# A change to a kernel

A Trainium2 kernel in raw Bass for eight cores. Each change is traced through the code before it is run; then its result is given, and at the end why.

## The inputs

From the reference program:

~~~python
kernel_name = 'mk_seq_postln_d1_jaxref_2048_7a1d29'
def setup_inputs(seed: int = 0):
    np.random.seed(seed)
    _w = jnp.asarray
    def _L0_attn_setup():
        import jax, jax.numpy as jnp
        import numpy as np
        B, T, D = (4, 2048, 2048)
        HS, NH, NG = (128, 16, 4)
        R = NH // NG
        key = jax.random.key(seed)
        ks = jax.random.split(key, 8)
        s = 0.02
        return {'x': jax.random.normal(ks[0], (B, T, D), dtype=jnp.float32), 'WQ': jax.random.normal(ks[1], (HS * NH, D), dtype=jnp.float32) * s, 'bQ': jax.random.normal(ks[2], (HS * NH,), dtype=jnp.float32) * s, 'WK': jax.random.normal(ks[3], (HS * NG, D), dtype=jnp.float32) * s, 'bK': jax.random.normal(ks[4], (HS * NG,), dtype=jnp.float32) * s, 'WV': jax.random.normal(ks[5], (HS * NG, D), dtype=jnp.float32) * s, 'bV': jax.random.normal(ks[6], (HS * NG,), dtype=jnp.float32) * s, 'proj': jax.random.normal(ks[7], (HS * NH, D), dtype=jnp.float32) * s}
    _L0_attn_in = _L0_attn_setup()
    def _L0_ffn_setup():
        import jax, jax.numpy as jnp
        import numpy as np
        B, S, H, I = (1, 64, 2048, 6144)
        def _quantized_matmul(x, w, scale):
            wq = w.astype(jnp.float8_e4m3fn).astype(x.dtype)
            y = jnp.einsum('bsi,io->bso', x, wq)
            return y * scale
        key = jax.random.key(seed)
        ks = jax.random.split(key, 7)
        return {'x': jax.random.normal(ks[0], (B, S, H), dtype=jnp.float32), 'gate_w': jax.random.normal(ks[1], (H, I), dtype=jnp.float32) * 0.02, 'up_w': jax.random.normal(ks[2], (H, I), dtype=jnp.float32) * 0.02, 'down_w': jax.random.normal(ks[3], (I, H), dtype=jnp.float32) * 0.02, 'gate_scale': jax.random.uniform(ks[4], (I,), dtype=jnp.float32, minval=0.5, maxval=1.5), 'up_scale': jax.random.uniform(ks[5], (I,), dtype=jnp.float32, minval=0.5, maxval=1.5), 'down_scale': jax.random.uniform(ks[6], (H,), dtype=jnp.float32, minval=0.5, maxval=1.5)}
    _L0_ffn_in = _L0_ffn_setup()
    _d = {
        "L0_attn_x": _L0_attn_in["x"],
        "L0_attn_WQ": _L0_attn_in["WQ"],
        "L0_attn_bQ": _L0_attn_in["bQ"],
        "L0_attn_WK": _L0_attn_in["WK"],
        "L0_attn_bK": _L0_attn_in["bK"],
        "L0_attn_WV": _L0_attn_in["WV"],
        "L0_attn_bV": _L0_attn_in["bV"],
        "L0_attn_proj": _L0_attn_in["proj"],
        "L0_ffn_gate_w": _L0_ffn_in["gate_w"],
        "L0_ffn_up_w": _L0_ffn_in["up_w"],
        "L0_ffn_down_w": _L0_ffn_in["down_w"],
        "L0_ffn_gate_scale": _L0_ffn_in["gate_scale"],
        "L0_ffn_up_scale": _L0_ffn_in["up_scale"],
        "L0_ffn_down_scale": _L0_ffn_in["down_scale"],
    }
    _x0 = _d["L0_attn_x"]
    _d["L0_attn_x"] = jax.random.normal(jax.random.fold_in(jax.random.key(seed), 1), (4, 2048, 2048), dtype=_x0.dtype)
    del _x0
    return _d
~~~

## The kernel

This version passes the check below. Parts that the changes do not touch are left out, as marked.

~~~python
import contextlib
import numpy as np
import ml_dtypes
import concourse.bass as bass
import concourse.mybir as mybir
from concourse.bass_utils import run_bass_kernel_spmd
from concourse.alu_op_type import AluOpType
AF = mybir.ActivationFunctionType
AX = mybir.AxisListType
F32 = mybir.dt.float32
BF16 = mybir.dt.bfloat16
I32 = mybir.dt.int32
ADD, SUB, MUL, MAXOP = AluOpType.add, AluOpType.subtract, AluOpType.mult, AluOpType.max
BAND, BOR = AluOpType.bitwise_and, AluOpType.bitwise_or
INV_SQRT_HS = 0.08838834764831845
B, T, D, I = 4, 2048, 2048, 6144
DC, IC, NQ, NTOK = D // 128, I // 128, 8, 1024
NCORES = 2 * B
CHUNKS = [[0, 3, 4, 7, 8, 11, 12, 15], [1, 2, 5, 6, 9, 10, 13, 14]]
EXT = [256 * (q + 1) for q in range(NQ)]
EXPBITS, HALFBIT = 0x7F800000, 0x00400000
SHIFT = float(2 ** 20)
MAGIC_MIN = 1.5 * 2.0 ** 14
PIECES = [(k, i, p) for i in range(2) for k in "gu" for p in range(2)]
NP_EARLY = len(PIECES)
STEP_P = []
# ... lines 27 to 33 left out
NPC = len(PIECES)
assert NPC == 288
ND_AT = [sum(1 for x in PIECES[:j + 1] if x[0] == "d") for j in range(NPC)]
PIECE = {x: j for j, x in enumerate(PIECES)}
NF0 = 42
SPILL = {x: j for j, x in enumerate((i, h) for i in range(IC) for h in range(2) if h or i >= NF0)}
NX = 96
KV_FIRST = {0: 0, 1: 16, 2: 64, 3: 80}
Q_FIRST = {0: 32, 1: 48}
SQN, XFN, WRN = 6, 4, 4
def phase_of(n):
    for sc, f in KV_FIRST.items():
        if f <= n < f + DC:
            return ("kv", sc, n - f)
    for h, f in Q_FIRST.items():
        if f <= n < f + DC:
            return ("q", h, n - f)
PHASES = [(0, "kv", 0, 0), (16, "kv", 1, 8), (32, "q", 0, 16), (48, "q", 1, 20), (64, "kv", 2, 24), (80, "kv", 3, 32)]
EVICT_AFTER = {f + DC - 1 + 5: (f, kind, k, e0) for f, kind, k, e0 in PHASES if f + DC - 1 + 5 < NX}
EVICT_END = PHASES[-1]
WQ_AT = {12 + (5 * w) // 4: w for w in range(DC)}
RND_A1 = {66: 1, 67: 1, 70: 1, 71: 1, 74: 1, 75: 1, 78: 1, 79: 1}
assert sum(RND_A1.values()) == NP_EARLY
NG = [(EXT[q] + 511) // 512 for q in range(NQ)]
GW = [[min(512, EXT[q] - 512 * g) for g in range(NG[q])] for q in range(NQ)]
G0 = [sum(NG[:q]) for q in range(NQ + 1)]
SCOL = [0, 512, 1024] + [0] * (NQ - 3)
PROJ_AT = [0, 0, 2, 3, 3, 4, 4, 0]
SCORE_AT = [3, None, 4, 5, 6, 7, None, None]
TURNS = [(k, q, g) for q in range(NQ) for k, g in [("p", g) for g in range(NG[q])] + [("z", -1)]]
TURNS = [(k, q - 1 if k == "z" else q, g) for k, q, g in TURNS if k == "p" or q] + [("z", NQ - 1, -1)]
TURN = {x: j for j, x in enumerate(TURNS)}
def build_program():
    nc = bass.Bass("TRN2", target_bir_lowering=False)
    dram = lambda n, s, d, k="ExternalInput": nc.dram_tensor(n, s, d, kind=k).ap()
    x_seq_t = dram("x_seq_t", [D, T], F32)
# ... lines 70 to 72 left out
    wkt = dram("wkt", [D, 512], F32)
    wvt = dram("wvt", [D, 512], F32)
# ... lines 75 to 87 left out
    sc_d = dram("sc_d", [48, 128, 2048], BF16, k="Internal")
# ... lines 89 to 91 left out
    BASE = 16512
    def at(n, kb, s, d):
        return nc.alloc_sbuf_tensor_at(n, s, d, offset=BASE + int(kb * 1024))
    def sem(n):
        return es.enter_context(nc.semaphore(n))
    BVI = at("BVI", 0, [128, 512], F32)
    QW = [at(f"QW{p}", 2 + 4 * p, [128, 1024], F32) for p in range(4)]
    QM = [at(f"QM{p}", 18 + 4 * p, [128, 1024], F32) for p in range(2)]
    WG = [at(f"WG{p}", 26 + 8 * p, [128, 2048], BF16) for p in range(2)]
    WU = [at(f"WU{p}", 30 + 8 * p, [128, 2048], BF16) for p in range(2)]
    KH = [at(f"KH{s}", 42 + 16 * s, [128, 2048], BF16) for s in range(4)]
    KL = [at(f"KL{s}", 46 + 16 * s, [128, 2048], BF16) for s in range(4)]
    VH = [at(f"VH{s}", 50 + 16 * s, [128, 2048], BF16) for s in range(4)]
    VL = [at(f"VL{s}", 54 + 16 * s, [128, 2048], BF16) for s in range(4)]
    WKR = [at(f"WKR{i}", 58 + 4 * i, [128, 512], F32) for i in range(WRN)]
    WVR = [at(f"WVR{i}", 60 + 4 * i, [128, 512], F32) for i in range(WRN)]
    WQH = at("WQH", 74, [128, DC * 512], BF16)
    WQL = at("WQL", 90, [128, DC * 512], BF16)
    WQX = [at("WQXa", 106, [128, 2048], F32), at("WQXb", 2, [128, 2048], F32)]
    WQT = at("WQT", 114, [128, 1024], F32)
    WQR = [at(f"WQR{i}", 118 + 2 * i, [128, 512], F32) for i in range(2)]
    QZ = at("QZ", 106, [128, 8 * 2 * 4 * 128], BF16)
    WKH = at("WKH", 122, [128, DC * 512], BF16)
    WKL = at("WKL", 138, [128, DC * 512], BF16)
    WVH = at("WVH", 154, [128, DC * 512], BF16)
    WVL = at("WVL", 170, [128, DC * 512], BF16)
    SQH = [at(f"SQH{i}", 186 + 2 * i, [128, 512], BF16) for i in range(SQN)]
    SQL = [at(f"SQL{i}", 187 + 2 * i, [128, 512], BF16) for i in range(SQN)]
    XF = [at(f"XF{i}", 198 + 2 * i, [128, 512], F32) for i in range(XFN)]
    PSH = at("PSH", 122, [128, 4 * D], BF16)
    PSL = at("PSL", 138, [128, 4 * D], BF16)
# ... lines 123 to 126 left out
    ZH = at("ZH", 180, [128, 512], BF16)
    ZL = at("ZL", 181, [128, 512], BF16)
    PT = [at(f"PT{i}", 182 + 2 * i, [128, 1024], BF16) for i in range(3)]
    MSK = [at(f"MSK{i}", 188 + i, [128, 512], BF16) for i in range(2)]
    ACC = at("ACC", 190, [128, D], F32)
    PRJ = [at(f"PRJ{i}", (2, 10, 18, 198)[i], [128, D], F32) for i in range(4)]
    R = [at(f"R{i}", 154 + 8 * i, [128, D], F32) for i in range(2)]
    XNH = [at(f"XNH{i}", 170 + 8 * i, [128, D], BF16) for i in range(2)]
    XNL = [at(f"XNL{i}", 174 + 8 * i, [128, D], BF16) for i in range(2)]
    XO = [at(f"XO{i}", 190 + 8 * i, [128, D], F32) for i in range(2)]
    XT = [at(f"XT{i}", 42 + 32 * i, [128, 4, 2, DC, 128], BF16) for i in range(2)]
    GS = [at(f"GS{i}", 190 + 2 * i, [128, 512], F32) for i in range(2)]
    FF = [at(f"FF{i}", 194 + 2 * i, [128, 512], F32) for i in range(2)]
    FO = [at(f"FO{i}", 198 + 2 * i, [128, 1024], BF16) for i in range(2)]
    DO = [at(f"DO{i}", 202 + 2 * i, [128, 1024], BF16) for i in range(2)]
    F0 = [at(f"F0_{i}", 106 + 2 * i, [128, 1024], BF16) for i in range(NF0)]
    WD = [at(f"WD{i}", 2 + 4 * i, [128, 2048], BF16) for i in range(6)]
    DSC = at("DSC", 26, [128, D], F32)
    Y = [at(f"Y{i}", 42 + 8 * i, [128, D], F32) for i in range(4)]
    F0T = at("F0T", 106 + 2 * NF0, [128, 1024 * (IC - NF0)], BF16)
    F1 = [at(f"F1_{g}", (74 if g < 4 else 106) + 8 * g, [128, 4096], BF16) for g in range(12)]
    TD = [at(f"TD{i}", 202 + 2 * i, [128, 512], F32) for i in range(2)]
    small = [BASE + 206 * 1024]
    def sm(n, cols, d=F32):
        t = nc.alloc_sbuf_tensor_at(n, [128, cols], d, offset=small[0])
        small[0] += -(-cols * (2 if d == BF16 else 4) // 32) * 32
        assert small[0] <= 229344
        return t
    IDB = sm("IDB", 128, BF16)
    GSC, USC = sm("GSC", IC), sm("USC", IC)
    BQR, BQ8, BQS, BK = sm("BQR", 16), sm("BQ8", 8), sm("BQS", 4), sm("BK", 4)
    NEGM = [sm(f"NEGM{i}", 1) for i in range(2)]
    RS = [sm(f"RS{i}", 4) for i in range(2)]
    RSUM = sm("RSUM", 1)
    RR = [sm(f"RR{i}", 1) for i in range(2)]
    STATS = sm("STATS", 96)
    MV, VE, SD, R0, T1, RSTD, NMR = [sm(n, 8) for n in ("MV", "VE", "SD", "R0", "T1", "RSTD", "NMR")]
    with contextlib.ExitStack() as st:
        PSA = st.enter_context(nc.psum_tensor("PSA", [128, 2048], F32))
        PSB = st.enter_context(nc.psum_tensor("PSB", [128, 2048], F32))
    with contextlib.ExitStack() as st:
        st.enter_context(nc.psum_tensor("PSA_again", [128, 2048], F32))
        TB = [st.enter_context(nc.psum_tensor(f"TB{i}", [128, 1024], BF16)) for i in range(4)]
    bank = [PSA[:, 512 * i:512 * (i + 1)] for i in range(4)] + [PSB[:, 512 * i:512 * (i + 1)] for i in range(4)]
    s_const, s_bqs, s_bvi, s_msk = sem("const_in"), sem("bq_summed"), sem("bv_scaled"), sem("mask_in")
    s_qw = [sem(f"ffn_raw_in{p}") for p in range(4)]
    s_qv, s_qd = sem("ffn_shifted"), sem("ffn_rounded")
    s_st = [sem(f"down_rounded_out{p}") for p in range(2)]
    s_xf = [sem(f"x_in{p}") for p in range(XFN)]
    s_xh, s_xl, s_xd = sem("x_hi"), sem("x_lo"), sem("x_used")
    s_wr = [sem(f"wkv_in{p}") for p in range(WRN)]
    s_wh, s_wl = sem("wkv_hi"), sem("wkv_lo")
    s_wq = [sem(f"wq_in{p}") for p in range(2)]
    s_wqa, s_wqr, s_wqh, s_wql = sem("wq_halved"), sem("wq_reduced"), sem("wq_hi"), sem("wq_lo")
    s_bk7, s_eh, s_el = sem("bank_summed"), sem("bank_hi"), sem("bank_lo")
    s_s, s_mx, s_ex, s_rr = sem("scores"), sem("max_ready"), sem("exp_done"), sem("rowsum_ready")
    s_ph, s_t, s_ev, s_pv = sem("p_split"), sem("pz_transposed"), sem("pzt_copied"), sem("pv_matmul")
    s_z, s_zh, s_zl = sem("z_scaled"), sem("z_hi"), sem("z_lo")
    s_pj = [sem(f"proj_in{p}") for p in range(4)]
    s_pa, s_psh, s_psl = sem("proj_added"), sem("proj_hi"), sem("proj_lo")
    s_xo = [sem(f"xo_in{p}") for p in range(2)]
    s_pm, s_ra, s_var, s_sd, s_rstd = sem("out_matmul"), sem("out_added"), sem("var_ready"), sem("std_ready"), sem("rstd_ready")
    s_nh, s_n1, s_nl = sem("xn_hi"), sem("xn_done"), sem("xn_lo")
    s_xt, s_xte = sem("xn_transposed"), sem("xt_copied")
    s_x1o = [sem(f"x1_out{p}") for p in range(2)]
    s_fo = [sem(f"f_out{p}") for p in range(2)]
    s_f0 = sem("f0_in")
    s_f1 = [sem(f"f1_in{p}") for p in range(12)]
    s_gm, s_um, s_gs, s_f, s_fh, s_fl = sem("gate_matmul"), sem("up_matmul"), sem("silu_done"), sem("f_done"), sem("f_hi"), sem("f_lo")
    s_wd = [sem(f"down_in{p}") for p in range(6)]
    s_dt, s_dm, s_de = sem("down_tile_used"), sem("down_matmul"), sem("down_read")
    s_yl, s_ds = sem("y_base_in"), sem("dsc_in")
    s_v2, s_sd2, s_r2, s_yn, s_yo = sem("var2_ready"), sem("std2_ready"), sem("rstd2_ready"), sem("y_done"), sem("y_out")
    proj_add = [3 * (j // 4) + max(j % 4 - 1, 0) for j in range(16)]
    proj_items = [(gg, k) for gg in range(4) for k in range(4)]
    def bank_done(e, f, kind, k, b):
        nb = 8 if kind == "kv" else 4
        if b == nb - 1:
            e.wait_ge(s_xd, f + DC)
        else:
            before = sum((7 if p[1] == "kv" else 3) for p in PHASES if p[0] < f)
            e.wait_ge(s_bk7, before + b + 1)
    def qz(q, hl, gg):
        o = ((q * 2 + hl) * 4 + gg) * 128
        return QZ[:, o:o + 128]
    def q_half(h, hl, oc):
        v = QZ[:].rearrange("p (q l g c) -> p q l g c", q=8, l=2, g=4)
        return v[:, 4 * h:4 * h + 4, hl, oc, :]
    def sy(e):
        for n in range(NX):
            kind, k, d = phase_of(n)
            if n < DC:
                if n >= WRN:
                    e.wait_ge(s_wl, n - WRN + 1)
                e.dma_start(out=WKR[n % WRN][:], in_=wkt[n * 128:(n + 1) * 128, :]).then_inc(s_wr[n % WRN], 16)
                e.dma_start(out=WVR[n % WRN][:], in_=wvt[n * 128:(n + 1) * 128, :]).then_inc(s_wr[n % WRN], 16)
            if n >= XFN:
                e.wait_ge(s_xl, n - XFN + 1)
            src = x_seq_t if kind == "kv" else x_own_t
            e.dma_start(out=XF[n % XFN][:], in_=src[d * 128:(d + 1) * 128, k * 512:(k + 1) * 512]
                        ).then_inc(s_xf[n % XFN], 16)
        e.wait_ge(s_xd, NX - 4)
        for i in range(2):
            e.dma_start(out=MSK[i][:], in_=masks[i]).then_inc(s_msk, 16)
        e.wait_ge(s_pa, 12)
        e.dma_start(out=XO[1][:], in_=x_own[1]).then_inc(s_xo[1], 16)
        e.wait_ge(s_psl, 4)
        e.dma_start(out=XO[0][:], in_=x_own[0]).then_inc(s_xo[0], 16)
        for t in range(NQ):
            if t + 2 < NQ:
                e.wait_ge(s_ra, 4 * (t + 1))
                e.dma_start(out=XO[t % 2][:], in_=x_own[t + 2]).then_inc(s_xo[t % 2], 16)
            e.wait_ge(s_n1, t + 1)
            e.dma_start(out=sc_x1[t], in_=R[t % 2][:]).then_inc(s_x1o[t % 2], 16)
        for (i, h), m in SPILL.items():
            e.wait_ge(s_fl, 2 * i + h + 1)
            e.dma_start(out=sc_f[h, i], in_=FO[m % 2][:]).then_inc(s_fo[m % 2], 16)
            if i == 46 and h == 1:
                e.wait_ge(s_qd, NPC)
                e.wait_ge(s_st[0], 16 * 48)
                e.wait_ge(s_st[1], 16 * 48)
                for dk in range(6):
                    e.dma_start(out=WD[dk][:], in_=sc_d[dk]).then_inc(s_wd[dk], 16)
                e.wait_ge(s_um, 2 * 47)
                e.dma_start(out=DSC[:], in_=dscb).then_inc(s_ds, 16)
        for m in range(2):
            e.wait_ge(s_fo[m], 16 * (len(SPILL) // 2))
        e.dma_start(out=F0T[:].rearrange("p (i c) -> p i c", c=1024),
                    in_=sc_f[0, NF0:IC].rearrange("i p c -> p i c")).then_inc(s_f0, 16)
        for dk in range(6, 96):
            h, c, g = dk // 48, dk // 12 % 4, dk % 12
            e.wait_ge(s_dt, dk - 5)
            e.dma_start(out=WD[dk % 6][:], in_=sc_d[dk % 48]).then_inc(s_wd[dk % 6], 16)
            if c == 0 and g == 6:
                if h:
                    e.wait_ge(s_yo, 64)
                for t in range(4):
                    e.dma_start(out=Y[t][:], in_=sc_x1[4 * h + t]).then_inc(s_yl, 16)
            if dk in (14, 18, 22, 26):
                f1_load(e, (dk - 14) // 4)
            if 36 + 4 + 6 <= dk < 54:
                f1_load(e, dk - 42)
            if dk == 53:
                y_out(e, 0)
        y_out(e, 1)
        e.wait_ge(s_yo, 128)
    def f1_load(e, g):
        e.dma_start(out=F1[g][:].rearrange("p (i c) -> p i c", c=1024),
                    in_=sc_f[1, 4 * g:4 * g + 4].rearrange("i p c -> p i c")).then_inc(s_f1[g], 16)
    def y_out(e, h):
        for t in range(4):
            e.wait_ge(s_yn, 4 * h + t + 1)
            e.dma_start(out=y[4 * h + t], in_=Y[t][:]).then_inc(s_yo, 16)
    def gp(e):
        for w in range(DC):
            if w < 2:
                e.wait_ge(s_xl, 9 + w)
            else:
                e.wait_ge(s_wqa, w - 1)
            e.dma_start(out=WQX[w % 2][:], in_=wqt[w * 128:(w + 1) * 128, :]).then_inc(s_wq[w % 2], 16)
        def load(j):
            k, i, p = PIECES[j]
            src = {"g": wgate, "u": wup, "d": wdown}[k]
            e.dma_start(out=QW[j % 4][:], in_=src[i][:, p * 1024:(p + 1) * 1024]).then_inc(s_qw[j % 4], 16)
        e.wait_ge(s_wqa, DC)
        for j in range(4):
            load(j)
        for j in range(NP_EARLY):
            e.wait_ge(s_qd, j + 1)
            if j + 4 < NP_EARLY:
                load(j + 4)
        for j in range(16):
            gg, r = j // 4, j % 4
            if j == 3:
                e.wait_ge(s_xl, NX)
            if j >= 4:
                e.wait_ge(s_pa, proj_add[j - 4] + 1)
            e.dma_start(out=PRJ[j % 4][:], in_=proj[(gg + 4 * r) * 128:(gg + 4 * r + 1) * 128, :]
                        ).then_inc(s_pj[j % 4], 16)
        e.wait_ge(s_pa, 12)
        for j in range(NP_EARLY, NP_EARLY + 4):
            load(j)
        for j in range(NP_EARLY, NPC):
            k, i, p = PIECES[j]
            e.wait_ge(s_qd, j + 1)
            if k == "d":
                m = ND_AT[j] - 1
                e.dma_start(out=sc_d[i][:, p * 1024:(p + 1) * 1024], in_=DO[m % 2][:]).then_inc(s_st[m % 2], 16)
            if j + 4 < NPC:
                load(j + 4)
    def ac(e):
        nv = [0]
        def shift(n, last):
            for j in range(nv[0], min(nv[0] + n, last)):
                e.wait_ge(s_qw[j % 4], 16 * (j // 4 + 1))
                if j >= 2:
                    e.wait_ge(s_qd, j - 1)
                e.activation(QM[j % 2][:], QW[j % 4][:], AF.Copy, bias=0.0, scale=SHIFT).then_inc(s_qv, 1)
            nv[0] = min(nv[0] + n, last)
        for dst, src in ((IDB, eyeb), (BQR, bq), (BK, bk), (GSC, gsc), (USC, usc), (BVI, bvb)):
            e.dma_start(out=dst[:], in_=src).then_inc(s_const, 16)
        def evict_hi(f, kind, k, e0):
            if kind == "kv":
                for b in range(8):
                    bank_done(e, f, kind, k, b)
                    if b < 4:
                        e.activation(KH[k][:, b * 512:(b + 1) * 512], bank[b], AF.Identity,
                                     bias=BK[:, b:b + 1], scale=1.0).then_inc(s_eh, 1)
                    else:
                        e.activation(VH[k][:, (b - 4) * 512:(b - 3) * 512], bank[b], AF.Copy).then_inc(s_eh, 1)
            else:
                if k == 0:
                    e.wait_ge(s_bqs, 1)
                for oc in range(4):
                    bank_done(e, f, kind, k, oc)
                    e.activation(q_half(k, 0, oc), bank[4 * k + oc].rearrange("p (a b) -> p a b", b=128),
                                 AF.Identity, bias=BQS[:, oc:oc + 1], scale=1.0).then_inc(s_eh, 1)
        for n in range(NX):
            if n < DC:
                e.wait_ge(s_wr[n % WRN], 32 * (n // WRN + 1))
                e.activation(WKH[:, n * 512:(n + 1) * 512], WKR[n % WRN][:], AF.Copy)
                e.activation(WVH[:, n * 512:(n + 1) * 512], WVR[n % WRN][:], AF.Copy).then_inc(s_wh, 1)
            e.wait_ge(s_xf[n % XFN], 16 * (n // XFN + 1))
            if n >= SQN:
                e.wait_ge(s_xd, n - SQN + 1)
            e.activation(SQH[n % SQN][:], XF[n % XFN][:], AF.Copy).then_inc(s_xh, 1)
            if n - 1 in WQ_AT:
                w = WQ_AT[n - 1]
                e.wait_ge(s_wqr, w + 1)
                e.activation(WQH[:, w * 512:(w + 1) * 512], WQR[w % 2][:], AF.Copy).then_inc(s_wqh, 1)
            if n in EVICT_AFTER:
                e.wait_ge(s_const, 96)
                evict_hi(*EVICT_AFTER[n])
# ... lines 360 to 364 left out
        def expo(q):
            e.wait_ge(s_mx, q + 1)
            if q >= 2:
                e.wait_ge(s_ph, G0[q - 1])
                e.wait_ge(s_rr, q - 1)
            for g in range(NG[q]):
                w = GW[q][g]
                o = SCOL[q] + g * 512
                e.activation(P32[q % 2][:, g * 512:g * 512 + w], PSA[:, o:o + w], AF.Exp, bias=NEGM[q % 2][:],
                             scale=1.0, accum_out=RS[q % 2][:, g:g + 1]).then_inc(s_ex, 1)
        def pt_copy(q, g):
            n, j, w = G0[q] + g, TURN["p", q, g], GW[q][g]
            e.wait_ge(s_t, j + 1)
            if n >= 3:
                e.wait_ge(s_pv, n - 2)
            e.activation(PT[n % 3][:, 0:2 * w], TB[j % 2][:, 0:2 * w], AF.Copy).then_inc(s_ev, 1)
        def zt_copy(q):
            j = TURN["z", q, -1]
            e.wait_ge(s_t, j + 1)
            e.activation(QZ[:, q * 1024:(q + 1) * 1024], TB[j % 2][:], AF.Copy).then_inc(s_ev, 1)
        for q in range(3):
            expo(q)
        for q in range(NQ):
# ... lines 388 to 394 left out
            for gg, k in proj_items[sum(PROJ_AT[:q]):sum(PROJ_AT[:q + 1])]:
                if k == 2:
                    e.wait_ge(s_pa, 3 * gg + 3)
                    e.activation(PSH[:, gg * D:(gg + 1) * D], ACC[:], AF.Copy).then_inc(s_psh, 1)
            if q:
                zt_copy(q - 1)
            e.wait_ge(s_z, q + 1)
            e.activation(ZH[:], Z32[:], AF.Copy).then_inc(s_zh, 1)
        zt_copy(7)
        def xt_copy(t, k):
            e.wait_ge(s_xt, 4 * t + k + 1)
            dst = XT[t // 4][:, t % 4, k // 2, 8 * (k % 2):8 * (k % 2) + 8, :]
            e.activation(dst, TB[k][:].rearrange("p (a b) -> p a b", b=128), AF.Copy).then_inc(s_xte, 1)
        def norm(t):
            rs, nm = RSTD[:, t % 2:t % 2 + 1], NMR[:, t % 2:t % 2 + 1]
            e.wait_ge(s_rstd, t + 1)
            if t >= 2:
                e.wait_ge(s_xt, 4 * (t - 1))
            e.activation(XNH[t % 2][:], R[t % 2][:], AF.Identity, bias=nm, scale=rs).then_inc(s_nh, 1)
            e.activation(R[t % 2][:], R[t % 2][:], AF.Identity, bias=nm, scale=rs).then_inc(s_n1, 1)
        for t in range(NQ):
            if t:
                xt_copy(t - 1, 0)
                xt_copy(t - 1, 1)
            e.wait_ge(s_var, t + 1)
            e.activation(SD[:, t % 2:t % 2 + 1], VE[:, t % 2:t % 2 + 1], AF.Sqrt).then_inc(s_sd, 1)
            if t:
                xt_copy(t - 1, 2)
                xt_copy(t - 1, 3)
            norm(t)
        def silu(k):
            i, h = k // 2, k % 2
            e.wait_ge(s_gm, k + 1)
            if k >= 2:
                e.wait_ge(s_f, k - 1)
            e.activation(GS[h][:], bank[4 * (i % 2) + h], AF.Silu, scale=GSC[:, i:i + 1]).then_inc(s_gs, 1)
        def f_hi(k):
            i, h = k // 2, k % 2
            e.wait_ge(s_f, k + 1)
            m = SPILL.get((i, h))
            if m is not None and m >= 2:
                e.wait_ge(s_fo[m % 2], 16 * (m // 2))
            if k == 48:
                e.wait_ge(s_x1o[0], 64)
                e.wait_ge(s_x1o[1], 64)
            e.activation(f_slot(i, h)[:, 0:512], FF[h][:], AF.Copy).then_inc(s_fh, 1)
        e.wait_ge(s_pa, 12)
        shift(1, NPC)
        for k in range(4):
            xt_copy(7, k)
        for i in range(IC + 1):
            if i:
                silu(2 * i - 2)
                silu(2 * i - 1)
                shift(1, NPC if i == IC else min(STEP_P[i] + 1, NPC))
                f_hi(2 * i - 2)
                f_hi(2 * i - 1)
            if i < IC:
                shift(STEP_P[i] + 1 - nv[0], NPC)
        for h in range(2):
            for t in range(4):
                n = 4 * h + t
                e.wait_ge(s_v2, n + 1)
                e.activation(SD[:, 4 + t:5 + t], VE[:, 4 + t:5 + t], AF.Sqrt).then_inc(s_sd2, 1)
                e.wait_ge(s_r2, n + 1)
                e.activation(Y[t][:], Y[t][:], AF.Identity, bias=NMR[:, 4 + t:5 + t], scale=RSTD[:, 4 + t:5 + t]
                             ).then_inc(s_yn, 1)
    def f_slot(i, h):
        m = SPILL.get((i, h))
        return F0[i] if m is None else FO[m % 2]
    def dv(e):
        nr = [0]
        def rnd(n):
            for j in range(nr[0], nr[0] + n):
# ... lines 469 to 477 left out
                else:
                    out = (WG if k == "g" else WU)[i % 2][:, p * 1024:(p + 1) * 1024]
                    if i >= 2:
                        e.wait_ge(s_gm if k == "g" else s_um, 2 * (i - 1))
                e.tensor_scalar(mi, mi, EXPBITS, HALFBIT, BAND, BOR)
                e.drain()
                e.scalar_tensor_tensor(w[:], m[:], MAGIC_MIN, w[:], MAXOP, SUB)
                e.drain()
                e.scalar_tensor_tensor(out, m[:], MAGIC_MIN, w[:], MAXOP, SUB).then_inc(s_qd, 1)
            nr[0] += n
        def evict_lo(f, kind, k, e0):
            if kind == "kv":
                for b in range(8):
                    e.wait_ge(s_eh, e0 + b + 1)
                    if b < 4:
                        e.scalar_tensor_tensor(KL[k][:, b * 512:(b + 1) * 512], bank[b], BK[:, b:b + 1],
                                               KH[k][:, b * 512:(b + 1) * 512], ADD, SUB).then_inc(s_el, 1)
                    else:
                        o = (b - 4) * 512
                        e.tensor_tensor(VL[k][:, o:o + 512], bank[b], VH[k][:, o:o + 512], SUB).then_inc(s_el, 1)
            else:
                for oc in range(4):
                    e.wait_ge(s_eh, e0 + oc + 1)
                    e.scalar_tensor_tensor(q_half(k, 1, oc), bank[4 * k + oc].rearrange("p (a b) -> p a b", b=128),
                                           BQS[:, oc:oc + 1], q_half(k, 0, oc), ADD, SUB).then_inc(s_el, 1)
        def wq_lo(w):
            e.wait_ge(s_wqh, w + 1)
            e.tensor_tensor(WQL[:, w * 512:(w + 1) * 512], WQR[w % 2][:], WQH[:, w * 512:(w + 1) * 512], SUB
                            ).then_inc(s_wql, 1)
        for n in range(NX):
            if n < DC:
                sl = slice(n * 512, (n + 1) * 512)
                e.wait_ge(s_wh, n + 1)
                e.tensor_tensor(WKL[:, sl], WKR[n % WRN][:], WKH[:, sl], SUB)
                e.tensor_tensor(WVL[:, sl], WVR[n % WRN][:], WVH[:, sl], SUB).then_inc(s_wl, 1)
            e.wait_ge(s_xh, n + 1)
            e.tensor_tensor(SQL[n % SQN][:], XF[n % XFN][:], SQH[n % SQN][:], SUB).then_inc(s_xl, 1)
            if n - 2 in WQ_AT:
                wq_lo(WQ_AT[n - 2])
# ... lines 517 to 539 left out
        def rowmax(q):
            e.wait_ge(s_s, q + 1)
            if q >= 2:
                e.wait_ge(s_ex, G0[q - 1])
            e.tensor_reduce(NEGM[q % 2][:], PSA[:, SCOL[q]:SCOL[q] + EXT[q]], AX.X, MAXOP, negate=True
                            ).then_inc(s_mx, 1)
        def p_split(q):
            for g in range(NG[q]):
# ... lines 548 to 552 left out
                e.drain()
                e.tensor_tensor(PLl[:, sl], P32[q % 2][:, sl], PHh[:, sl], SUB).then_inc(s_ph, 1)
            e.tensor_reduce(RSUM[:], RS[q % 2][:, 0:NG[q]], AX.X, ADD)
            e.drain()
# ... lines 557 to 560 left out
        def proj_step(gg, k):
# ... lines 562 to 570 left out
            else:
                e.wait_ge(s_psh, gg + 1)
                sl = slice(gg * D, (gg + 1) * D)
                e.tensor_tensor(PSL[:, sl], ACC[:], PSH[:, sl], SUB).then_inc(s_psl, 1)
            e.drain()
        rowmax(0)
# ... lines 577 to 579 left out
        for q in range(NQ):
# ... lines 581 to 594 left out
            e.wait_ge(s_zh, q + 1)
            e.tensor_tensor(ZL[:], Z32[:], ZH[:], SUB).then_inc(s_zl, 1)
        def newton(c, done):
            cc = slice(c, c + 1)
# ... lines 599 to 607 left out
            e.drain()
            e.scalar_tensor_tensor(NMR[:, cc], MV[:, 0:1], -1.0, RSTD[:, cc], MUL, MUL).then_inc(done, 1)
        def xn_lo(t):
            e.wait_ge(s_n1, t + 1)
            if t >= 2:
                e.wait_ge(s_xt, 4 * (t - 1))
            e.tensor_tensor(XNL[t % 2][:], R[t % 2][:], XNH[t % 2][:], SUB).then_inc(s_nl, 1)
        for t in range(NQ):
            e.wait_ge(s_xo[t % 2], 16 * (t // 2 + 1))
            if t >= 2:
                e.wait_ge(s_x1o[t % 2], 16 * (t // 2))
            for c in range(4):
                sl = slice(c * 512, (c + 1) * 512)
                e.wait_ge(s_pm, 4 * t + c + 1)
                e.tensor_tensor(R[t % 2][:, sl], bank[c], XO[t % 2][:, sl], ADD).then_inc(s_ra, 1)
                e.drain()
                e.bn_stats(STATS[:, 6 * c:6 * c + 6], R[t % 2][:, sl])
# ... lines 625 to 632 left out
        for i in range(IC + 1):
            if i:
# ... lines 635 to 644 left out
                for k in (2 * i - 2, 2 * i - 1):
                    h = k % 2
                    f = f_slot(i - 1, h)
                    e.wait_ge(s_fh, k + 1)
                    e.tensor_tensor(f[:, 512:1024], FF[h][:], f[:, 0:512], SUB).then_inc(s_fl, 1)
            if i < IC:
                rnd(STEP_P[i] - nr[0])
        for h in range(2):
            if h == 0:
                e.wait_ge(s_ds, 16)
                for m in range(2):
                    e.wait_ge(s_st[m], 16 * 48)
            e.wait_ge(s_yl, 64 * (h + 1))
            for c in range(4):
                sl = slice(c * 512, (c + 1) * 512)
                for t in range(4):
                    if t == 3:
                        e.wait_ge(s_dt, h * 48 + c * 12 + 12)
                    else:
                        e.wait_ge(s_dm, 3 * (4 * h + c) + t + 1)
                    e.tensor_tensor(TD[t % 2][:], bank[d_bank(c) + t], DSC[:, sl], MUL).then_inc(s_de, 1)
                    e.drain()
                    e.tensor_tensor(Y[t][:, sl], Y[t][:, sl], TD[t % 2][:], ADD)
                    e.drain()
                    e.bn_stats(STATS[:, 24 * t + 6 * c:24 * t + 6 * c + 6], Y[t][:, sl])
                    if c == 3:
                        e.drain()
                        e.bn_aggr(MV[:, 0:2], STATS[:, 24 * t:24 * t + 24])
                        e.drain()
                        e.tensor_single_scalar(VE[:, 4 + t:5 + t], MV[:, 1:2], 1e-5, ADD).then_inc(s_v2, 1)
                        e.wait_ge(s_sd2, 4 * h + t + 1)
                        e.drain()
                        newton(4 + t, s_r2)
    def d_bank(c):
        return 4 * (c % 2)
    def z_bank(q):
        return PSB[:, 1024 + 512 * (q % 2):1536 + 512 * (q % 2)]
    def pe(e):
        for n in range(NX):
            kind, k, d = phase_of(n)
            f, _, _, e0 = [p for p in PHASES if p[0] <= n][-1]
            if n < DC:
                e.wait_ge(s_wl, n + 1)
            if kind == "q":
                e.wait_ge(s_wql, d + 1)
            e.wait_ge(s_xl, n + 1)
            xh, xl = SQH[n % SQN], SQL[n % SQN]
            st, sp = d == 0, d == DC - 1
            if kind == "kv":
                for oc in range(4):
                    if st and k:
                        e.wait_ge(s_el, {1: 0, 2: 16, 3: 24}[k] + oc + 1)
                    sl = slice(d * 512 + oc * 128, d * 512 + (oc + 1) * 128)
                    e.matmul(bank[oc], WKH[:, sl], xh[:], start=st, stop=False)
                    e.matmul(bank[oc], WKH[:, sl], xl[:], start=False, stop=False)
                    mm = e.matmul(bank[oc], WKL[:, sl], xh[:], start=False, stop=sp)
                    if sp:
                        mm.then_inc(s_bk7, 1)
                wh, wl = WVH[:, d * 512:(d + 1) * 512], WVL[:, d * 512:(d + 1) * 512]
                for ss in range(4):
                    if st and k:
                        e.wait_ge(s_el, {1: 4, 2: 20, 3: 28}[k] + ss + 1)
                    sl = slice(ss * 128, (ss + 1) * 128)
                    e.matmul(bank[4 + ss], xh[:, sl], wh, start=st, stop=False)
                    e.matmul(bank[4 + ss], xh[:, sl], wl, start=False, stop=False)
                    mm = e.matmul(bank[4 + ss], xl[:, sl], wh, start=False, stop=sp)
                    if ss == 3:
                        mm.then_inc(s_xd, 1)
                    elif sp:
                        mm.then_inc(s_bk7, 1)
            else:
                for oc in range(4):
# ... lines 717 to 723 left out
                    if oc == 3:
                        mm.then_inc(s_xd, 1)
                    elif sp:
                        mm.then_inc(s_bk7, 1)
        def scores(q):
            if q == 0:
# ... lines 730 to 732 left out
            if q >= 3:
                e.wait_ge(s_ex, G0[2] if q == 3 else G0[q])
            for g in range(NG[q]):
                w, o = GW[q][g], SCOL[q] + 512 * g
# ... lines 737 to 745 left out
                if last:
                    e.matmul(out, IDB[:], MSK[q % 2][:, 0:w], start=False, stop=True).then_inc(s_s, 1)
        def turn_free(j):
            if j >= 2:
                e.wait_ge(s_ev, j - 1)
        def p_transpose(q, g):
            n, j, w = G0[q] + g, TURN["p", q, g], GW[q][g]
            e.wait_ge(s_ph, n + 1)
            if n == 0:
                e.wait_ge(s_el, 40)
            turn_free(j)
            tb = TB[j % 2]
            for k, src in enumerate((PHh, PLl)):
                for b in range(w // 128):
                    mm = e.transpose(tb[:, k * w + b * 128:k * w + (b + 1) * 128],
                                     src[:, g * 512 + b * 128:g * 512 + (b + 1) * 128], IDB[:])
            mm.then_inc(s_t, 1)
        def values(q, g):
            n, w = G0[q] + g, GW[q][g]
# ... lines 765 to 769 left out
            for j in range(nj):
# ... lines 771 to 774 left out
                mm = e.matmul(out, pl, vh, start=False, stop=g == NG[q] - 1 and j == nj - 1)
            mm.then_inc(s_pv, 1)
        def z_transpose(q):
            j = TURN["z", q, -1]
            e.wait_ge(s_zl, q + 1)
            turn_free(j)
            tb = TB[j % 2]
            for k, src in enumerate((ZH, ZL)):
                for gg in range(4):
                    mm = e.transpose(tb[:, (k * 4 + gg) * 128:(k * 4 + gg + 1) * 128],
                                     src[:, gg * 128:(gg + 1) * 128], IDB[:])
            mm.then_inc(s_t, 1)
        scores(0)
        scores(1)
# ... lines 789 to 801 left out
        def project(t):
# ... lines 803 to 806 left out
            for c in range(4):
                if t:
                    e.wait_ge(s_ra, 4 * (t - 1) + c + 1)
                for gg in range(4):
# ... lines 811 to 814 left out
                    mm = e.matmul(bank[c], zl, PSH[:, o:o + 512], start=False, stop=gg == 3)
                mm.then_inc(s_pm, 1)
        def xn_transpose(t):
            for k in range(4):
# ... lines 819 to 829 left out
                for j in range(8):
                    d = 8 * (k % 2) + j
                    mm = e.transpose(TB[k][:, j * 128:(j + 1) * 128], src[:, d * 128:(d + 1) * 128], IDB[:])
                mm.then_inc(s_xt, 1)
        for t in range(NQ):
            project(t)
# ... lines 836 to 839 left out
        def gate_up(i, k, halves):
            wt = (WG, WU)[k][i % 2]
            e.wait_ge(s_qd, PIECE["gu"[k], i, 1] + 1)
            b = [bank[4 * (i % 2) + 2 * k + h].rearrange("p (a b) -> p a b", b=128) for h in range(2)]
            for h in halves:
                if i == 0:
                    e.wait_ge(s_ra, 32)
                    e.wait_ge(s_xte, 16 * (h + 1))
                elif i == 1:
                    e.wait_ge(s_xte, 32)
                else:
                    e.wait_ge((s_gs, s_f)[k], 2 * (i - 2) + h + 1)
            for d in range(DC):
                w = wt[:, d * 128:(d + 1) * 128]
                for h in halves:
                    e.matmul(b[h], w, XT[h][:, :, 0, d, :], start=d == 0, stop=False)
                    mm = e.matmul(b[h], w, XT[h][:, :, 1, d, :], start=False, stop=d == DC - 1)
                    if d == DC - 1:
                        mm.then_inc((s_gm, s_um)[k], 1)
        gate_up(0, 0, [0])
        gate_up(0, 1, [0])
        xn_transpose(7)
        gate_up(0, 0, [1])
        gate_up(0, 1, [1])
        for i in range(1, IC):
            gate_up(i, 0, [0, 1])
            gate_up(i, 1, [0, 1])
        for h in range(2):
            for c in range(4):
                b0 = d_bank(c)
                if h == 0 and c < 2:
                    e.wait_ge(s_gs, 94 + 2 * c)
                    e.wait_ge(s_f, 94 + 2 * c)
                else:
                    e.wait_ge(s_de, 16 * h + 4 * (c - 1))
                for g in range(12):
                    dk = h * 48 + c * 12 + g
                    e.wait_ge(s_wd[dk % 6], 16 * (dk // 6 + 1))
                    if c == 0 and h:
                        e.wait_ge(s_f1[g], 16)
                    for ii in range(4):
                        i = 4 * g + ii
                        if h == 0 and c == 0:
                            e.wait_ge(s_fl, 2 * i + 1)
                            if i == NF0:
                                e.wait_ge(s_f0, 16)
                        f, o = (F1[g], ii * 1024) if h else (F0[i], 0) if i < NF0 else (F0T, (i - NF0) * 1024)
                        w = WD[dk % 6][:, ii * 512:(ii + 1) * 512]
                        for t in range(4):
# ... lines 889 to 892 left out
                            if i == IC - 1 and t < 3:
                                mm.then_inc(s_dm, 1)
                    mm.then_inc(s_dt, 1)
    with nc.Block() as blk:
        blk.tensor(pe)
# ... lines 898 to 905 left out
    wkt = np.ascontiguousarray(WK.T)
    wvt = np.ascontiguousarray(WV.T)
    prj = np.ascontiguousarray(PRJ)
    def by_column(w):
        return w.reshape(DC, 128, IC, 128).transpose(2, 1, 0, 3).reshape(IC, 128, 2048)
# ... lines 911 to 943 left out
def assemble_output(results):
    Y = np.zeros((B, T, D), dtype=np.float32)
    for core, res in enumerate(results):
        b, m = core // 2, core % 2
        yc = np.asarray(res["y"]).reshape(NQ, 128, D)
        for lq, j in enumerate(CHUNKS[m]):
            Y[b, j * 128:(j + 1) * 128] = yc[lq]
    return Y
# ... lines 952 to 968 left out
~~~

## The check

Each version is built for the chip and then run in the instruction-level simulator with its race detector on. The run must end, and the outputs must be finite and agree with the reference within bounds. A version can fail by a data race, a semaphore race, a deadlock, NaN or inf, wrong values, a read of memory that it has not written, or a refusal by the build. The simulator fills memory that was never written with NaN and refuses most reads of bytes that still belong to an earlier tile.

## Change 1, to the kernel above

~~~diff
--- before.py
+++ after.py
@@ -145,6 +145,8 @@
     Y = [at(f"Y{i}", 42 + 8 * i, [128, D], F32) for i in range(4)]
     F0T = at("F0T", 106 + 2 * NF0, [128, 1024 * (IC - NF0)], BF16)
     F1 = [at(f"F1_{g}", (74 if g < 4 else 106) + 8 * g, [128, 4096], BF16) for g in range(12)]
+    WDL = WD[0:2] + [at(f"WDL{i}", 106 + 4 * i, [128, 2048], BF16) for i in range(8)] + \
+        [at(f"WDL{i}", 34 + 4 * (i - 8), [128, 2048], BF16) for i in range(8, 10)]
     TD = [at(f"TD{i}", 202 + 2 * i, [128, 512], F32) for i in range(2)]
     small = [BASE + 206 * 1024]
     def sm(n, cols, d=F32):
@@ -175,6 +177,8 @@
     s_xf = [sem(f"x_in{p}") for p in range(XFN)]
     s_xh, s_xl, s_xd = sem("x_hi"), sem("x_lo"), sem("x_used")
     s_wr = [sem(f"wkv_in{p}") for p in range(WRN)]
+    s_zero = sem("zero_set")
+    s_wv0, s_wk0 = sem("wv0_in"), sem("wk0_split")
     s_wh, s_wl = sem("wkv_hi"), sem("wkv_lo")
     s_wq = [sem(f"wq_in{p}") for p in range(2)]
     s_wqa, s_wqr, s_wqh, s_wql = sem("wq_halved"), sem("wq_reduced"), sem("wq_hi"), sem("wq_lo")
@@ -194,6 +198,7 @@
     s_f1 = [sem(f"f1_in{p}") for p in range(12)]
     s_gm, s_um, s_gs, s_f, s_fh, s_fl = sem("gate_matmul"), sem("up_matmul"), sem("silu_done"), sem("f_done"), sem("f_hi"), sem("f_lo")
     s_wd = [sem(f"down_in{p}") for p in range(6)]
+    s_wl3 = sem("last_down_in")
     s_dt, s_dm, s_de = sem("down_tile_used"), sem("down_matmul"), sem("down_read")
     s_yl, s_ds = sem("y_base_in"), sem("dsc_in")
     s_v2, s_sd2, s_r2, s_yn, s_yo = sem("var2_ready"), sem("std2_ready"), sem("rstd2_ready"), sem("y_done"), sem("y_out")
@@ -215,6 +220,9 @@
     def sy(e):
         for n in range(NX):
             kind, k, d = phase_of(n)
+            if n == 0:
+                e.dma_start(out=WKR[0][:], in_=wkt[0:128, :]).then_inc(s_wr[0], 16)
+                continue
             if n < DC:
                 if n >= WRN:
                     e.wait_ge(s_wl, n - WRN + 1)
@@ -253,7 +261,7 @@
             e.wait_ge(s_fo[m], 16 * (len(SPILL) // 2))
         e.dma_start(out=F0T[:].rearrange("p (i c) -> p i c", c=1024),
                     in_=sc_f[0, NF0:IC].rearrange("i p c -> p i c")).then_inc(s_f0, 16)
-        for dk in range(6, 96):
+        for dk in range(6, 86):
             h, c, g = dk // 48, dk // 12 % 4, dk % 12
             e.wait_ge(s_dt, dk - 5)
             e.dma_start(out=WD[dk % 6][:], in_=sc_d[dk % 48]).then_inc(s_wd[dk % 6], 16)
@@ -268,16 +276,25 @@
                 f1_load(e, dk - 42)
             if dk == 53:
                 y_out(e, 0)
+            if dk >= 64 and dk < 74:
+                e.dma_start(out=WDL[dk - 62][:], in_=sc_d[dk - 26]).then_inc(s_wl3, 16)
         y_out(e, 1)
-        e.wait_ge(s_yo, 128)
+        e.wait_ge(s_yo, 16 * 11)
     def f1_load(e, g):
         e.dma_start(out=F1[g][:].rearrange("p (i c) -> p i c", c=1024),
                     in_=sc_f[1, 4 * g:4 * g + 4].rearrange("i p c -> p i c")).then_inc(s_f1[g], 16)
     def y_out(e, h):
         for t in range(4):
-            e.wait_ge(s_yn, 4 * h + t + 1)
-            e.dma_start(out=y[4 * h + t], in_=Y[t][:]).then_inc(s_yo, 16)
+            if h and t == 3:
+                for c in range(4):
+                    sl = slice(c * 512, (c + 1) * 512)
+                    e.wait_ge(s_yn, 8 + c)
+                    e.dma_start(out=y[7][:, sl], in_=Y[3][:, sl]).then_inc(s_yo, 16)
+            else:
+                e.wait_ge(s_yn, 4 * h + t + 1)
+                e.dma_start(out=y[4 * h + t], in_=Y[t][:]).then_inc(s_yo, 16)
     def gp(e):
+        e.dma_start(out=WVR[0][:], in_=wvt[0:128, :]).then_inc(s_wv0, 16)
         for w in range(DC):
             if w < 2:
                 e.wait_ge(s_xl, 9 + w)
@@ -323,6 +340,9 @@
                     e.wait_ge(s_qd, j - 1)
                 e.activation(QM[j % 2][:], QW[j % 4][:], AF.Copy, bias=0.0, scale=SHIFT).then_inc(s_qv, 1)
             nv[0] = min(nv[0] + n, last)
+        e.dma_start(out=XF[0][:], in_=x_seq_t[0:128, 0:512]).then_inc(s_xf[0], 16)
+        e.wait_ge(s_zero, 1)
+        e.activation(SD[:, 0:1], R0[:, 0:1], AF.Copy)
         for dst, src in ((IDB, eyeb), (BQR, bq), (BK, bk), (GSC, gsc), (USC, usc), (BVI, bvb)):
             e.dma_start(out=dst[:], in_=src).then_inc(s_const, 16)
         def evict_hi(f, kind, k, e0):
@@ -342,14 +362,17 @@
                     e.activation(q_half(k, 0, oc), bank[4 * k + oc].rearrange("p (a b) -> p a b", b=128),
                                  AF.Identity, bias=BQS[:, oc:oc + 1], scale=1.0).then_inc(s_eh, 1)
         for n in range(NX):
-            if n < DC:
-                e.wait_ge(s_wr[n % WRN], 32 * (n // WRN + 1))
+            if n < DC and n:
+                e.wait_ge(s_wr[n % WRN], 32 * (n // WRN + 1) - (16 if n % WRN == 0 else 0))
                 e.activation(WKH[:, n * 512:(n + 1) * 512], WKR[n % WRN][:], AF.Copy)
                 e.activation(WVH[:, n * 512:(n + 1) * 512], WVR[n % WRN][:], AF.Copy).then_inc(s_wh, 1)
             e.wait_ge(s_xf[n % XFN], 16 * (n // XFN + 1))
             if n >= SQN:
                 e.wait_ge(s_xd, n - SQN + 1)
             e.activation(SQH[n % SQN][:], XF[n % XFN][:], AF.Copy).then_inc(s_xh, 1)
+            if n == 0:
+                e.wait_ge(s_wv0, 16)
+                e.activation(WVH[:, 0:512], WVR[0][:], AF.Copy).then_inc(s_wh, 1)
             if n - 1 in WQ_AT:
                 w = WQ_AT[n - 1]
                 e.wait_ge(s_wqr, w + 1)
@@ -457,8 +480,10 @@
                 e.wait_ge(s_v2, n + 1)
                 e.activation(SD[:, 4 + t:5 + t], VE[:, 4 + t:5 + t], AF.Sqrt).then_inc(s_sd2, 1)
                 e.wait_ge(s_r2, n + 1)
-                e.activation(Y[t][:], Y[t][:], AF.Identity, bias=NMR[:, 4 + t:5 + t], scale=RSTD[:, 4 + t:5 + t]
-                             ).then_inc(s_yn, 1)
+                for c in range(4 if n == 7 else 1):
+                    sl = slice(c * 512, (c + 1) * 512) if n == 7 else slice(0, D)
+                    e.activation(Y[t][:, sl], Y[t][:, sl], AF.Identity, bias=NMR[:, 4 + t:5 + t],
+                                 scale=RSTD[:, 4 + t:5 + t]).then_inc(s_yn, 1)
     def f_slot(i, h):
         m = SPILL.get((i, h))
         return F0[i] if m is None else FO[m % 2]
@@ -504,7 +529,18 @@
             e.wait_ge(s_wqh, w + 1)
             e.tensor_tensor(WQL[:, w * 512:(w + 1) * 512], WQR[w % 2][:], WQH[:, w * 512:(w + 1) * 512], SUB
                             ).then_inc(s_wql, 1)
+        e.memset(R0[:], 0.0).then_inc(s_zero, 1)
         for n in range(NX):
+            if n == 0:
+                e.wait_ge(s_wr[0], 16)
+                e.tensor_copy(WKH[:, 0:512], WKR[0][:])
+                e.drain()
+                e.tensor_tensor(WKL[:, 0:512], WKR[0][:], WKH[:, 0:512], SUB).then_inc(s_wk0, 1)
+                e.wait_ge(s_xh, 1)
+                e.tensor_tensor(SQL[0][:], XF[0][:], SQH[0][:], SUB).then_inc(s_xl, 1)
+                e.wait_ge(s_wh, 1)
+                e.tensor_tensor(WVL[:, 0:512], WVR[0][:], WVH[:, 0:512], SUB).then_inc(s_wl, 1)
+                continue
             if n < DC:
                 sl = slice(n * 512, (n + 1) * 512)
                 e.wait_ge(s_wh, n + 1)
@@ -658,7 +694,9 @@
             for c in range(4):
                 sl = slice(c * 512, (c + 1) * 512)
                 for t in range(4):
-                    if t == 3:
+                    if h and c == 3:
+                        e.wait_ge(s_dt, 84 + t + 1)
+                    elif t == 3:
                         e.wait_ge(s_dt, h * 48 + c * 12 + 12)
                     else:
                         e.wait_ge(s_dm, 3 * (4 * h + c) + t + 1)
@@ -683,7 +721,9 @@
         for n in range(NX):
             kind, k, d = phase_of(n)
             f, _, _, e0 = [p for p in PHASES if p[0] <= n][-1]
-            if n < DC:
+            if n == 0:
+                e.wait_ge(s_wk0, 1)
+            elif n < DC:
                 e.wait_ge(s_wl, n + 1)
             if kind == "q":
                 e.wait_ge(s_wql, d + 1)
@@ -700,6 +740,8 @@
                     mm = e.matmul(bank[oc], WKL[:, sl], xh[:], start=False, stop=sp)
                     if sp:
                         mm.then_inc(s_bk7, 1)
+                if n == 0:
+                    e.wait_ge(s_wl, 1)
                 wh, wl = WVH[:, d * 512:(d + 1) * 512], WVL[:, d * 512:(d + 1) * 512]
                 for ss in range(4):
                     if st and k:
@@ -864,6 +906,20 @@
         for i in range(1, IC):
             gate_up(i, 0, [0, 1])
             gate_up(i, 1, [0, 1])
+        def last_chunk(b0):
+            for t in range(4):
+                for i in range(IC):
+                    g, ii = i // 4, i % 4
+                    if t == 0 and ii == 0:
+                        if g < 2:
+                            e.wait_ge(s_wd[g], 16 * 15)
+                        elif g == 2:
+                            e.wait_ge(s_wl3, 160)
+                    w = WDL[g][:, ii * 512:(ii + 1) * 512]
+                    o = ii * 1024 + t * 128
+                    e.matmul(bank[b0 + t], F1[g][:, o:o + 128], w, start=i == 0, stop=False)
+                    mm = e.matmul(bank[b0 + t], F1[g][:, o + 512:o + 640], w, start=False, stop=i == IC - 1)
+                mm.then_inc(s_dt, 1)
         for h in range(2):
             for c in range(4):
                 b0 = d_bank(c)
@@ -872,6 +928,9 @@
                     e.wait_ge(s_f, 94 + 2 * c)
                 else:
                     e.wait_ge(s_de, 16 * h + 4 * (c - 1))
+                if h and c == 3:
+                    last_chunk(b0)
+                    continue
                 for g in range(12):
                     dk = h * 48 + c * 12 + g
                     e.wait_ge(s_wd[dk % 6], 16 * (dk // 6 + 1))
~~~

### Trace

1. Hunks in order.
 - `WDL`: twelve weight tiles. Two are `WD[0:2]`, eight sit at 106+4i KiB and two at 34 and 38 KiB.
 - Semaphores `s_zero`, `s_wv0`, `s_wk0`, `s_wl3` are new.
 - `sy`, n=0: loads only `WKR[0]`.
 - `sy`, down loop: ends at dk 85 and adds ten `WDL` loads on `s_wl3`. The final `s_yo` wait becomes 176.
 - `y_out`: the last tile is stored in four column pieces.
 - `gp`: loads `WVR[0]` on `s_wv0`.
 - `ac`: loads `XF[0]`, does a warm-up Copy from `R0` to `SD`, changes the `s_wr` counts, does the V part of n=0 late, and normalises n=7 in four pieces.
 - `dv`: memsets `R0`, has its own n=0 body, and takes new `s_dt` waits in the last chunk.
 - `pe`: splits the n=0 waits and adds `last_chunk`.

2. Start-up, possible circular wait. DVE runs `e.memset(R0[:], 0.0).then_inc(s_zero, 1)` before any wait. ACT issues the `XF[0]` DMA, waits `s_zero` 1, does the Copy, issues the constants, then at n=0 skips the `s_wr` block and waits `s_xf[0]` 16. It writes `SQH[0]` (`s_xh` 1), waits `s_wv0` 16, writes `WVH` (`s_wh` 1).
 DVE waits `s_wr[0]` 16, makes `WKH` and `WKL` (`s_wk0` 1), waits `s_xh` 1 and makes `SQL` (`s_xl` 1), then waits `s_wh` 1 and makes `WVL` (`s_wl` 1). PE waits `s_wk0`, `s_xl`, runs K, then waits `s_wl` 1 and runs V. Every wait is fed by something earlier; no cycle.

3. Are the bytes of n=0 ordered? `WKH[:, 0:512]` is written by `tensor_copy` and read by the next DVE op. The Trainium skill's VectorE page warns that the implicit flush does not make a same-engine read safe, but an explicit `e.drain()` stands between. `WKR[0]` is covered by the DVE wait on `s_wr[0]`. `WVR[0]` is covered for ACT by `s_wv0`, and for DVE through `s_wh` 1, which ACT raises after that wait. `XF[0]` reaches DVE through `s_xh`. PE reads `WKH`/`WKL` after `s_wk0`, whose carrier follows the drained copy. Each reader has its producer.

4. Do the slot counts still agree? `s_wr[0]`: n=0 gives 16, n=4 gives 48, n=8 gives 80, n=12 gives 112. ACT waits `32*(n//4+1)-16`: at n=4, 48; at n=8, 80; at n=12, 112. For n=1, 32 against two loads. The second load of slot 0 is issued behind `s_wl` 1, and that increment follows DVE's wait for 16, so no later increment can meet that wait. `sy` overwrites `WKR[0]` and `WVR[0]` at n=4 only after `s_wl` 1, which is DVE's last read of them; ACT's read of `WVR[0]` precedes `s_wh` 1.
 `s_xf[0]`: 16 from the ACT queue, then `sy` at n=6 makes 32 after `s_xl` 1. ACT at n=6 waits 32. `s_wh` and `s_wl` still reach n+1 per trip, so the n=1 waits for 2 hold.

5. Does the DVE `continue` at n=0 skip something needed? The printed tail of the body is `if n - 2 in WQ_AT`, whose least key is 12, so it does not fire at n=0. Lines 517 to 539 are partly the rest of that body and are left out; whether anything there is tied to n=0 cannot be read, and no guess is made. In `sy` the body after the branch contains only the three loads of n=0, all reissued elsewhere with source `x_seq_t[0:128, 0:512]`, which matches `phase_of(0)`.

6. Warm-up Copy: `R0` is written before `s_zero`; `SD[:, 0:1]` is next written by ACT's own Sqrt and its next DVE use follows `s_sd`. DVE rewrites `R0` in `newton` (partly left out), far after waits on `s_xh`, which ACT raises after the Copy on a strict FIFO queue. No unwritten byte is read.

7. `WDL` addresses. The 106 tiles cover 106 to 138. `F1[4]` begins at 106+32=138 and `F1[3]` ends at 106, so the tiles fit exactly between. The other two cover 34 to 42: `DSC` is 26 to 34, `Y[0]` starts at 42. `WD` is 2 to 26. Former owners: `F0[0..15]` at 106 to 138 and `WG[1]`, `WU[1]` at 34 to 42.
 Could a load land while PE still reads `F0`? The first load sits in trip dk=64 after `e.wait_ge(s_dt, 59)`. All of h=0 is dk 0 to 47, so `s_dt` 48 is passed. PE completes matmuls in order, so gate/up reads of `WG[1]` are done too, and PE's waits on `s_qd` and `s_fl` put the DVE and ACT writes before them. That question closes on the 59.

8. `WDL` contents. Trips 64 to 73 fill `WDL[2]` to `WDL[11]` from `sc_d[38]` to `sc_d[47]`; chunk 3 is `sc_d[36+g]`, so g=2 gets 38 and g=11 gets 47. Trip 84: 84%6=0, `sc_d[36]` into `WD[0]`; trip 85: `sc_d[37]` into `WD[1]`. Their counts are 84//6+1=15 and 85//6+1=15, so 16*15 fits. WAR at 84: wait `s_dt` 79, that is dk 78 finished, the last user of `WD[0]`. `s_wl3` takes 10*16=160 and only the total is awaited, so partial increments from several transfers cannot satisfy it. The `sc_d` writes were awaited through `s_st` before `sy`'s first read.

9. `last_chunk` arithmetic. `b0 = d_bank(3)` = 4, banks 4 to 7. Before it PE waits `s_de` ≥ 16+8=24, so DVE has read chunk 1 of h=1 from those banks. `F1[g]` holds four 1024-column blocks, high in 0 to 511 and low in 512 to 1023; `o = ii*1024 + t*128` and `o + 512` address t=0 to 3 within them, last end 3072+384+640=4096. Each bank has one start at i=0 and one stop at i=47, both on a full 512-column output. `s_f1[g]` was awaited at h=1, c=0 on the same engine.
 Prior `s_dt` is 84 (dk 0 to 83). t=0 gives 85, t=3 gives 88; DVE waits `84 + t + 1`. DVE then reads bank 4+t while PE fills bank 5+t: separate banks, so no collision. `sy`'s largest `s_dt` wait is 80, met before `last_chunk`. The missing `s_dm` increments of this chunk have no remaining waiter, since the `h and c == 3` branch comes first.

10. Output tail. ACT raises `s_yn` once for n=0 to 6 (7), then four times: 8, 9, 10, 11. `y_out` for t=3, h=1 waits 8+c and stores columns of piece c, disjoint from the pieces ACT still writes. `s_yo`: 4+3+4=11 transfers, 176. The mid wait 64 at dk=54 still precedes any h=1 store. The in-place ACT pieces follow `s_r2`, after DVE's statistics of `Y[3]`.

11. Legality: fp32 to bf16 `tensor_copy` in SBUF, plain DMAs from GpSimd and ACT, four more semaphores on roughly a hundred. Nothing refused in the printed lines.

12. Weighing: no fault found. The riskiest new access is the load of `WDL[2..9]` over `F0`, closed by `e.wait_ge(s_dt, dk - 5)` at dk=64. The residual doubt is the unseen tail of the DVE loop at n=0. The forecast is that the version should pass.

Verdict before the run: it passes the check (chance of passing: 88 in 100).

### Result

The version passed the check. It also gave the right result on a Trainium2 chip.

## Why change 1 passed

A near version read memory that it had not written, or went out of bounds:

~~~text
RuntimeError: Attempt to read data for sbuf tensor SD_238 (id: 201) accessed memory that's uninitialized
~~~

From that version to this one:

~~~diff
--- before.py
+++ after.py
@@ -178,4 +178,5 @@
     s_xh, s_xl, s_xd = sem("x_hi"), sem("x_lo"), sem("x_used")
     s_wr = [sem(f"wkv_in{p}") for p in range(WRN)]
+    s_zero = sem("zero_set")
     s_wv0, s_wk0 = sem("wv0_in"), sem("wk0_split")
     s_wh, s_wl = sem("wkv_hi"), sem("wkv_lo")
@@ -341,5 +342,6 @@
             nv[0] = min(nv[0] + n, last)
         e.dma_start(out=XF[0][:], in_=x_seq_t[0:128, 0:512]).then_inc(s_xf[0], 16)
-        e.activation(SD[:, 0:1], SD[:, 0:1], AF.Copy, bias=0.0, scale=0.0)
+        e.wait_ge(s_zero, 1)
+        e.activation(SD[:, 0:1], R0[:, 0:1], AF.Copy)
         for dst, src in ((IDB, eyeb), (BQR, bq), (BK, bk), (GSC, gsc), (USC, usc), (BVI, bvb)):
             e.dma_start(out=dst[:], in_=src).then_inc(s_const, 16)
@@ -528,4 +530,5 @@
             e.tensor_tensor(WQL[:, w * 512:(w + 1) * 512], WQR[w % 2][:], WQH[:, w * 512:(w + 1) * 512], SUB
                             ).then_inc(s_wql, 1)
+        e.memset(R0[:], 0.0).then_inc(s_zero, 1)
         for n in range(NX):
             if n == 0:
~~~

The place closest to breaking is ACT's new warm-up Copy, placed ahead of any wait for an input. It reads `R0[:, 0:1]`. The only earlier writer is DVE's first instruction, `e.memset(R0[:], 0.0).then_inc(s_zero, 1)`, which covers all 8 columns. `e.wait_ge(s_zero, 1)` orders the read behind it. The memset waits on nothing, so that wait cannot deadlock.

The near version had `e.activation(SD[:, 0:1], SD[:, 0:1], AF.Copy, bias=0.0, scale=0.0)` with no earlier writer of `SD`. Its message names `SD_238` as uninitialized: `scale=0.0` does not remove the read. The rule comes from the check as stated and the message: an fp32 input of an activation, like `SD` here, must be written before it is read, whatever it is multiplied by. In the printed code `SD[:, 0:1]` is later rewritten by the Sqrt, so whether the near version would harm a chip is not shown; not run.

The other large risk, loading `WDL[2]` to `WDL[9]` over `F0`, is closed by `e.wait_ge(s_dt, dk - 5)`: 59 at dk=64, past the 48 groups of h=0.

The trace in hindsight. The forecast was right. Step 4 is false in one place: `XFN` is 4, so `sy` refills `XF[0]` at n=4, behind `s_xl` 1, and ACT's wait of `s_xf[0]` for 32 is at n=4; trip n=6 uses `XF[2]`. The order that it concludes still holds. Step 5 is false where it gives the three loads of n=0 one source: only the `XF[0]` load reads `x_seq_t[0:128, 0:512]`, while `WKR[0]` is loaded from `wkt` in the `sy` branch itself and `WVR[0]` from `wvt` in `gp`. Step 6 decided the place where the near version failed: it names the memset of `R0` before `s_zero` and concludes that no unwritten byte is read. Step 7 closes the reuse of `F0` with 59 against 48, and steps 8 to 10 recount correctly: 160 on `s_wl3`, 85 to 88 on `s_dt`, 176 on `s_yo`.

Step 6 rests in part on left-out lines, the rewriting of `R0` in `newton` and DVE's use of `SD` after `s_sd`; step 5 leaves the tail of the DVE loop open. The pass, in the simulator and on the chip, shows no fault from either.

To carry over. When a change adds a warm-up instruction ahead of the first loads, find who writes its input operand before it and the wait that orders the two; on an fp32 input a scale of zero is still a read.
